# Parallel attention and top-2 mixture-of-experts layer with layer norms

A Trainium2 kernel in raw Bass, and a series of changes to it. Each change is traced through the code, then its result is given.

Tokens are processed in blocks of 512; each trip of the engine loops runs the expert layer of block `i` while the attention of block `i + 1` is prepared. The tensor engine issues score units into `s_ps`, weighted values into `up_ps` and expert products into `up_ps` and `y_ps`; the scalar engine does `Exp` and `Gelu`, the vector engine splits, reduces and accumulates, and the pool engine makes `h_lo`, `xres` and the final result. The sync engine's `block_moves` re-lays `q_hl`, `k_hl`, the maxima, the gates and `o_sb` through DRAM scratch such as `q_dram` and `o_dram`. All buffers are fixed, and everything across engines or DMAs is ordered by counting semaphores, whose thresholds grow with the block number once the setup is done. Constants such as `MAX0`, `NORM_AT`, `WO_AT` and `LAG` set at which of the 32 steps of a trip each piece is issued.

## The inputs

The reference program's inputs, by name, type and shape:

~~~text
L0_attn_x: float32 [32, 256, 128]
L0_attn_Wq: float32 [128, 128]
L0_attn_bq: float32 [128]
L0_attn_Wk: float32 [128, 128]
L0_attn_bk: float32 [128]
L0_attn_Wv: float32 [128, 128]
L0_attn_bv: float32 [128]
L0_attn_Wl: float32 [128, 128]
L0_attn_bl: float32 [128]
L0_attn_Wo: float32 [128, 128]
L0_attn_bo: float32 [128]
L0_ffn_gate_w: float32 [128, 8]
L0_ffn_gate_b: float32 [8]
L0_ffn_w1: float32 [8, 128, 512]
L0_ffn_b1: float32 [8, 512]
L0_ffn_w2: float32 [8, 512, 128]
L0_ffn_b2: float32 [8, 128]
L0_ffn_ln_g: float32 [128]
L0_ffn_ln_b: float32 [128]
~~~

## The kernel

This version passes the check below.

~~~python
from contextlib import ExitStack
import numpy as np
import concourse.bass as bass
from concourse import mybir
from concourse.alu_op_type import AluOpType as ALU
F32 = mybir.dt.float32
F32R = mybir.dt.float32r
ACT = mybir.ActivationFunctionType
AX = mybir.AxisListType
P = 128
D = 128
SEQ = 256
BLK = 512
T = BLK // P
H = 16
HD = D // H
PL = H // 4
E = 8
FF = 512
FC = FF // P
NCH = E * FC
EPS = 1e-5
TEMP = 0.9
SCALE = 1.0 / float(np.sqrt(HD))
RING = 10
HRING = 4
LAG = 8
PSLOTS = 2
UNITS = H
MAX0 = 10
NORM_AT = 5
WO_AT = 8
MT_AT = 28
STAGE = 6
DOWN_AT = (-1, -1, -1, 0, 1, 2, 3, 4)
GT_AT = 1
ACCT_AT = 6
XT_AT = 8
QK_AT = 11
UP0_AT = 13
def build(nc, x, wq, bq, wk, bk, wv, bv, wl, wlp, bl, blp, wo, bo, gate_w, gate_b, w1, b1t, w2, b2t,
          ln_g, ln_b, out):
    NB = x.shape[0] * x.shape[1] // BLK
    x_blk = x.rearrange("(b s) (p u) d -> b p s (u d)", s=2, u=2)
    out_blk = out.rearrange("(b s) (p u) d -> b p s (u d)", s=2, u=2)
    with ExitStack() as ctx:
        def sb(name, shape, dt=F32):
            return ctx.enter_context(nc.sbuf_tensor(name, shape, dt))
        def ps(name, shape):
            return ctx.enter_context(nc.psum_tensor(name, shape, F32))
        def sem(name):
            return ctx.enter_context(nc.semaphore(name))
        q_dram = nc.dram_tensor("q_dram", [4, 32, PL, BLK], F32).ap()
        k_dram = nc.dram_tensor("k_dram", [4, 32, PL, BLK], F32).ap()
        m_dram = nc.dram_tensor("m_dram", [4, PL, BLK], F32).ap()
        g_dram = nc.dram_tensor("g_dram", [E, BLK], F32).ap()
        o_dram = nc.dram_tensor("o_dram", [4, 32, PL, BLK], F32).ap()
        w1_hi, w1_lo = sb("w1_hi", [P, NCH, P], F32R), sb("w1_lo", [P, NCH, P], F32R)
        w2_hi, w2_lo = sb("w2_hi", [P, NCH, P], F32R), sb("w2_lo", [P, NCH, P], F32R)
        wq_hi, wq_lo = sb("wq_hi", [P, D], F32R), sb("wq_lo", [P, D], F32R)
        wk_hi, wk_lo = sb("wk_hi", [P, D], F32R), sb("wk_lo", [P, D], F32R)
        wv_hi, wv_lo = sb("wv_hi", [P, D], F32R), sb("wv_lo", [P, D], F32R)
        gw_hi, gw_lo = sb("gw_hi", [P, E], F32R), sb("gw_lo", [P, E], F32R)
        wo_sb = sb("wo_sb", [P, D])
        cols = sb("cols", [P, 4])
        bv_col = sb("bv_col", [P, 1])
        b1_sb = sb("b1_sb", [P, NCH])
        b2_sb = sb("b2_sb", [P, E])
        gb_bc = sb("gb_bc", [P, E])
        v_bias = sb("v_bias", [P, D])
        res_bias = sb("res_bias", [P, D])
        lng_bc = sb("lng_bc", [P, D])
        ident = sb("ident", [P, P])
        gw_raw = sb("gw_raw", [P, E])
        before = sb("before", [P, E, E])
        pause = sb("pause", [P, 1])
        half = sb("half", [P, T])
        x_sb = sb("x_sb", [P, T, D])
        stats, mv, vare, rstd = sb("stats", [P, T, 6]), sb("mv", [P, T, 2]), sb("vare", [P, T]), sb("rstd", [P, T])
        xn = sb("xn", [P, T, D])
        xT_next = sb("xT_next", [P, 2, BLK], F32R)
        xT = sb("xT", [P, 2, BLK], F32R)
        Qs, Ks = sb("Qs", [P, PL, BLK], F32R), sb("Ks", [P, PL, BLK], F32R)
        V1 = sb("V1", [P, T, H, 2 * HD])
        mx = sb("mx", [P, T, H])
        mT = sb("mT", [H, BLK], F32R)
        prob = sb("prob", [P, PSLOTS, 2, BLK])
        o_sb = sb("o_sb", [P, PL, BLK])
        num, den = sb("num", [P, BLK]), sb("den", [P, BLK])
        xres, base = sb("xres", [P, T, D]), sb("base", [P, T, D])
        z, gexp, gate = sb("z", [P, T, E]), sb("gexp", [P, T, E]), sb("gate", [P, T, E])
        keep, gmax, gsum = sb("keep", [P, T, E]), sb("gmax", [P, T]), sb("gsum", [P, T])
        cmp_a, cmp_b = sb("cmp_a", [P, T, E, E]), sb("cmp_b", [P, T, E, E])
        gT = sb("gT", [E, BLK])
        G = sb("G", [P, E, BLK])
        h = sb("h", [P, HRING, BLK])
        h_hi, h_lo = sb("h_hi", [P, RING, BLK], F32R), sb("h_lo", [P, RING, BLK], F32R)
        q_hl, k_hl = h_hi[:, STAGE:STAGE + 2, :], h_hi[:, STAGE + 2:STAGE + 4, :]
        y_g, accT = sb("y_g", [P, BLK]), sb("accT", [P, BLK])
        stats2, mv2, vare2, rstd2 = sb("stats2", [P, T, 6]), sb("mv2", [P, T, 2]), sb("vare2", [P, T]), sb("rstd2", [P, T])
        fin = sb("fin", [P, T, D])
        up_ps = ps("up_ps", [P, 2, BLK])
        y_ps = ps("y_ps", [P, 2, BLK])
        s_ps = ps("s_ps", [P, 2, 2, BLK])
        a_ps, b_ps = y_ps[:, 0, :], y_ps[:, 1, :]
        mT_ps = s_ps[0:H, 0, 0, :]
        w_in = sem("w_in")
        stage_in = [sem("stage_in0"), sem("stage_in1")]
        stage_used = sem("stage_used")
        small_ready = sem("small_ready")
        const_ready = sem("const_ready")
        dve_const = sem("dve_const")
        w_hi_done = sem("w_hi_done")
        setup_pe = sem("setup_pe")
        x_in = sem("x_in")
        ln1_step = sem("ln1_step")
        rstd_ready = sem("rstd_ready")
        xn_ready = sem("xn_ready")
        xres_ready = sem("xres_ready")
        xT_ps_ready = sem("xT_ps_ready")
        xT_step = sem("xT_step")
        qkvg_ps = sem("qkvg_ps")
        strips_set = sem("strips_set")
        strips_stored = sem("strips_stored")
        qk_split = sem("qk_split")
        v_ready = sem("v_ready")
        z_step = sem("z_step")
        keep_step = sem("keep_step")
        qk_stored = sem("qk_stored")
        qk_loaded = sem("qk_loaded")
        scores_ready = sem("scores_ready")
        max_done = sem("max_done")
        mT_ps_ready = sem("mT_ps_ready")
        mT_ready = sem("mT_ready")
        m_stored = sem("m_stored")
        m_loaded = sem("m_loaded")
        exp_done = sem("exp_done")
        av_done = sem("av_done")
        o_out = sem("o_out")
        o_stored = sem("o_stored")
        o_loaded = sem("o_loaded")
        norm_step = sem("norm_step")
        wo_ps_ready = sem("wo_ps_ready")
        base_ready = sem("base_ready")
        gexp_ready = sem("gexp_ready")
        gate_step = sem("gate_step")
        gT_ps_ready = sem("gT_ps_ready")
        gT_ready = sem("gT_ready")
        g_stored = sem("g_stored")
        g_loaded = sem("g_loaded")
        xT_moved = sem("xT_moved")
        up_done = sem("up_done")
        gelu_done = sem("gelu_done")
        lo_done = sem("lo_done")
        down_done = sem("down_done")
        acc_step = sem("acc_step")
        accT_ps_ready = sem("accT_ps_ready")
        ln2_step = sem("ln2_step")
        rstd2_ready = sem("rstd2_ready")
        fin_step = sem("fin_step")
        out_done = sem("out_done")
        W_SMALL = 16 * 18
        LN1, LN2, ZST, KEEP, GST, NORM = 3, 4, 3, 6, 4, 2
        ACC = 2 * E
        def unit(n):
            return n // 4, n % 2 * 2, n // 2 % 2
        def has_max_unit(n):
            return MAX0 <= n < MAX0 + UNITS
        w1_v = w1.rearrange("e d f -> d e f")
        w2_v = w2.rearrange("e (c p) d -> p (e c) d", p=P)
        halves = [w1_v[:, 0:4, :], w1_v[:, 4:8, :], w2_v[:, 0:16, :], w2_v[:, 16:32, :]]
        block = ctx.enter_context(nc.Block())
        @block.sync
        def _(sp):
            for dst, src in ((cols[:, 0:1], bq), (cols[:, 1:2], bk), (cols[:, 2:3], blp), (bv_col[:, :], bv),
                             (xn[:, 0, :], wq), (xn[:, 1, :], wk), (xn[:, 2, :], wv), (xn[:, 3, :], wl),
                             (xres[:, 0, :], wlp), (wo_sb[:, :], wo), (gw_raw[:, :], gate_w), (b1_sb[:, :], b1t),
                             (b2_sb[:, :], b2t), (gb_bc[:, :], gate_b.partition_broadcast(P)),
                             (xres[:, 1, :], bl.partition_broadcast(P)), (res_bias[:, :], bo.partition_broadcast(P)),
                             (xres[:, 2, :], ln_b.partition_broadcast(P)), (lng_bc[:, :], ln_g.partition_broadcast(P))):
                sp.dma_start(dst, src).then_inc(w_in, 16)
            sp.dma_start(x_sb[:, :, :].rearrange("p (s u) d -> p s (u d)", s=2), x_blk[0]).then_inc(x_in, 16)
            for n in range(2):
                sp.dma_start(G[:, 4 * n:4 * n + 4, :], halves[n]).then_inc(stage_in[n], 16)
            def store_qk():
                for dram, t, src in ((q_dram, q_hl, (0, 0, 1)), (k_dram, k_hl, (0, 1, 0))):
                    for c in range(3):
                        sp.dma_start(dram[:, 8 * c:8 * c + 8, :, :].rearrange("j r g n -> (r g) j n"),
                                     t[:, src[c], :].bitcast(F32)).then_inc(qk_stored, 16)
            def load_qk():
                sp.dma_start(Qs[:, :, :].bitcast(F32), q_dram.rearrange("j r g n -> (j r) g n")).then_inc(qk_loaded, 16)
                sp.dma_start(Ks[:, :, :].bitcast(F32), k_dram.rearrange("j r g n -> (j r) g n")).then_inc(qk_loaded, 16)
            def block_moves(b, x_next, first=False, last=False):
                s = (lambda v: v) if isinstance(b, int) else sp.snap
                w_split, w_qks, w_max = s(b * 4 + 8), s(b * 96 + 192), s(b + 1)
                w_16, w_scores = s(b * 16 + 16), s(b * 2 * UNITS + 2 * UNITS)
                w_olast = s(b * 4 + 4)
                w_acc, w_up, w_xt = s(b * ACC), s(b * NCH), s(b * 2 + 2)
                sp.wait_ge(mT_ready, w_max)
                sp.dma_start(m_dram.rearrange("j g n -> (j g) n"), mT[:, :].bitcast(F32)).then_inc(m_stored, 16)
                sp.wait_ge(m_stored, w_16)
                sp.dma_start(Qs[24:P:32, :, :].bitcast(F32), m_dram).then_inc(m_loaded, 16)
                sp.wait_ge(xn_ready, w_max)
                sp.wait_ge(xres_ready, w_max)
                sp.dma_start(x_sb[:, :, :].rearrange("p (s u) d -> p s (u d)", s=2), x_next).then_inc(x_in, 16)
                if not first:
                    sp.wait_ge(up_done, w_up)
                else:
                    sp.wait_ge(xT_step, w_xt)
                sp.dma_start(xT[:, :, :].bitcast(F32), xT_next[:, :, :].bitcast(F32)).then_inc(xT_moved, 16)
                sp.wait_ge(gT_ready, w_max)
                sp.dma_start(g_dram, gT[:, :]).then_inc(g_stored, 16)
                sp.wait_ge(g_stored, w_16)
                if not first:
                    sp.wait_ge(acc_step, w_acc)
                sp.dma_start(G[:, :, :], g_dram.partition_broadcast(P)).then_inc(g_loaded, 16)
                if not last:
                    sp.wait_ge(qk_split, w_split)
                    store_qk()
                sp.wait_ge(o_out, w_olast)
                sp.dma_start(o_dram.rearrange("j r g n -> (j r) g n"), o_sb[:, :, :]).then_inc(o_stored, 16)
                sp.wait_ge(o_stored, w_16)
                sp.dma_start(num[:, :], o_dram[:, 0:8, :, :].rearrange("j r g n -> (r g) j n")).then_inc(o_loaded, 16)
                sp.dma_start(den[:, :], o_dram[:, 8:16, :, :].rearrange("j r g n -> (r g) j n")).then_inc(o_loaded, 16)
                if not last:
                    sp.wait_ge(qk_stored, w_qks)
                    sp.wait_ge(scores_ready, w_scores)
                    load_qk()
            sp.wait_ge(strips_set, 1)
            sp.dma_start(q_dram.rearrange("j r g n -> (j r) g n"), Ks[:, :, :].bitcast(F32)).then_inc(strips_stored, 16)
            sp.dma_start(k_dram.rearrange("j r g n -> (j r) g n"), Ks[:, :, :].bitcast(F32)).then_inc(strips_stored, 16)
            sp.wait_ge(strips_stored, 32)
            sp.wait_ge(qk_split, 4)
            store_qk()
            sp.wait_ge(qk_stored, 96)
            load_qk()
            block_moves(0, x_blk[1], first=True)
            with sp.Fori(0, NB - 2) as i:
                block_moves(i + 1, x_blk[2:NB][i])
            block_moves(NB - 1, x_blk[NB - 1], last=True)
        @block.gpsimd
        def _(pool):
            nc.gpsimd.memset(ident[:, :], 0.0)
            nc.gpsimd.memset(before[:, :, :], 1.0)
            nc.gpsimd.memset(half[:, :], -0.5).then_inc(const_ready, 1)
            pool.wait_ge(const_ready, 1)
            nc.gpsimd.affine_select(out=ident[:, :], in_=ident[:, :], compare_op=ALU.not_equal, fill=1.0,
                                    base=0, pattern=[[-1, P]], channel_multiplier=1).then_inc(const_ready, 1)
            nc.gpsimd.affine_select(out=before[:, :, :], in_=before[:, :, :], compare_op=ALU.is_gt, fill=0.0,
                                    base=0, pattern=[[1, E], [-1, E]], channel_multiplier=0).then_inc(const_ready, 1)
            pool.wait_ge(const_ready, 3)
            def rstd_of(b):
                pool.wait_ge(ln1_step, b * LN1 + 3)
                nc.gpsimd.tensor_tensor(rstd[:, :], vare[:, :], half[:, :], ALU.pow).then_inc(rstd_ready, 1)
            def residual(b, first):
                if not first:
                    pool.wait_ge(base_ready, b)
                pool.wait_ge(x_in, b * 16 + 16)
                nc.gpsimd.tensor_tensor(xres[:, :, :], x_sb[:, :, :], res_bias[:, :].unsqueeze(1).broadcast_to((P, T, D)),
                                        ALU.add).then_inc(xres_ready, 1)
            def low_part(b, n):
                pool.wait_ge(gelu_done, b * 2 * NCH + 2 * n + 2)
                if n >= RING:
                    pool.wait_ge(down_done, b * NCH + n - RING + 1)
                nc.gpsimd.tensor_tensor(h_lo[:, n % RING, :], h[:, n % HRING, :], h_hi[:, n % RING, :].bitcast(F32),
                                        ALU.subtract).then_inc(lo_done, 1)
            def rstd2_of(b):
                pool.wait_ge(ln2_step, b * LN2 + 3)
                nc.gpsimd.tensor_tensor(rstd2[:, :], vare2[:, :], half[:, :], ALU.pow).then_inc(rstd2_ready, 1)
            def result(b):
                pool.wait_ge(ln2_step, b * LN2 + 4)
                nc.gpsimd.tensor_tensor(fin[:, :, :], fin[:, :, :], lng_bc[:, :].unsqueeze(1).broadcast_to((P, T, D)),
                                        ALU.mult).then_inc(fin_step, 1)
                pool.wait_ge(fin_step, b * 2 + 1)
                nc.gpsimd.tensor_tensor(fin[:, :, :], fin[:, :, :], base[:, :, :], ALU.add).then_inc(fin_step, 1)
            pool.sem_inc(out_done, 16)
            pool.wait_ge(small_ready, 1)
            rstd_of(0)
            residual(0, True)
            rstd_of(1)
            with pool.Fori(0, NB - 1) as i:
                for n in range(NCH):
                    low_part(i, n)
                    if n == WO_AT + 1:
                        residual(i + 1, False)
                rstd_of(i + 2)
                rstd2_of(i)
                result(i)
            for n in range(NCH):
                low_part(NB - 1, n)
            rstd2_of(NB - 1)
            result(NB - 1)
        @block.scalar
        def _(act):
            act.wait_ge(small_ready, 1)
            def gate_exp(b):
                act.wait_ge(z_step, b * ZST + 2)
                nc.scalar.activation(gexp[:, :, :], z[:, :, :], ACT.Exp, scale=1.0 / TEMP).then_inc(gexp_ready, 1)
            def softmax_exp(b, n):
                act.wait_ge(scores_ready, b * 2 * UNITS + UNITS + n + 1)
                if n >= PSLOTS:
                    act.wait_ge(av_done, b * UNITS + n - PSLOTS + 1)
                nc.scalar.activation(prob[:, n % PSLOTS], s_ps[:, n % 2], ACT.Exp, scale=SCALE).then_inc(exp_done, 1)
            def gelu(b, n, stage_free):
                act.wait_ge(up_done, b * NCH + n + 1)
                if n >= HRING:
                    act.wait_ge(lo_done, b * NCH + n - HRING + 1)
                nc.scalar.activation(h[:, n % HRING, :], up_ps[:, n % 2, :], ACT.Gelu, bias=b1_sb[:, n:n + 1]).then_inc(gelu_done, 1)
                if n == STAGE:
                    act.wait_ge(*stage_free)
                if n >= RING:
                    act.wait_ge(down_done, b * NCH + n - RING + 1)
                nc.scalar.activation(h_hi[:, n % RING, :], up_ps[:, n % 2, :], ACT.Gelu, bias=b1_sb[:, n:n + 1]).then_inc(gelu_done, 1)
            def softmax_phase(b):
                gate_exp(b)
                for n in range(UNITS):
                    softmax_exp(b, n)
            def store_out(b):
                act.wait_ge(fin_step, b * 2 + 2)
                act.dma_start(out_blk[b], fin[:, :, :].rearrange("p (s u) d -> p s (u d)", s=2)).then_inc(out_done, 16)
            for n in range(2):
                act.wait_ge(stage_used, n + 1)
                act.dma_start(G[:, 4 * n:4 * n + 4, :].rearrange("p a (b c) -> p (a b) c", c=P),
                              halves[2 + n]).then_inc(stage_in[n], 16)
            softmax_phase(0)
            with act.Fori(0, NB - 1) as i:
                for n in range(NCH):
                    gelu(i, n, (qk_stored, i * 96 + 192))
                softmax_phase(i + 1)
                store_out(i)
            for n in range(NCH):
                gelu(NB - 1, n, (qk_split, NB * 4 + 4))
            store_out(NB - 1)
            act.wait_ge(out_done, 16 * NB + 16)
        @block.vector
        def _(dve):
            def setup():
                count = [0]
                def step(ins):
                    count[0] += 1
                    ins.then_inc(dve_const, 1)
                def stepped():
                    dve.wait_ge(dve_const, count[0])
                nc.vector.memset(Ks[:, :, :].bitcast(F32), -1.0).then_inc(strips_set, 1)
                nc.vector.memset(up_ps[:, :, :], 0.0)
                step(nc.vector.memset(V1[:, :, :, HD:2 * HD], 1.0))
                dve.wait_ge(w_in, W_SMALL)
                step(nc.vector.tensor_copy(base[:, 0, :], bv_col[:, :].broadcast_to((P, D))))
                assert count[0] == 2
                nc.vector.tensor_copy(wq_hi[:, :], xn[:, 0, :])
                step(nc.vector.tensor_copy(gw_hi[:, :], gw_raw[:, :]))
                stepped()
                nc.vector.tensor_tensor(wq_lo[:, :], xn[:, 0, :], wq_hi[:, :].bitcast(F32), ALU.subtract)
                nc.vector.tensor_tensor(gw_lo[:, :], gw_raw[:, :], gw_hi[:, :].bitcast(F32), ALU.subtract)
                nc.vector.tensor_tensor(res_bias[:, :], res_bias[:, :], xres[:, 2, :], ALU.add)
                dve.wait_ge(setup_pe, 1)
                nc.vector.tensor_copy(base[:, 1:3, :], a_ps[:, 0:2 * D].rearrange("p (a b) -> p a b", a=2)).then_inc(dve_const, 1)
                count[0] += 1
                assert count[0] == 4
                dve.wait_ge(setup_pe, 2)
                nc.vector.tensor_copy(wk_hi[:, :], b_ps[:, 0:D])
                step(nc.vector.tensor_copy(wv_hi[:, :], b_ps[:, D:2 * D]))
                stepped()
                nc.vector.tensor_tensor(wk_lo[:, :], b_ps[:, 0:D], wk_hi[:, :].bitcast(F32), ALU.subtract)
                nc.vector.tensor_tensor(wv_lo[:, :], b_ps[:, D:2 * D], wv_hi[:, :].bitcast(F32), ALU.subtract)
                nc.vector.tensor_tensor(v_bias[:, :], b_ps[:, 2 * D:3 * D], xres[:, 1, :], ALU.add)
                nc.vector.tensor_tensor(cols[:, 3:4], b_ps[:, 3 * D:3 * D + 1], cols[:, 2:3], ALU.add).then_inc(small_ready, 1)
                dve.wait_ge(small_ready, 1)
            def split_w(n):
                stage = G[:, 4 * (n % 2):4 * (n % 2) + 4, :].rearrange("p a (b c) -> p (a b) c", c=P)
                hi, lo = ((w1_hi, w1_lo), (w2_hi, w2_lo))[n // 2]
                at = slice(16 * (n % 2), 16 * (n % 2) + 16)
                dve.wait_ge(stage_in[n % 2], 16 * (n // 2) + 16)
                nc.vector.tensor_copy(hi[:, at, :], stage).then_inc(w_hi_done, 1)
                dve.wait_ge(w_hi_done, n + 1)
                nc.vector.tensor_tensor(lo[:, at, :], stage, hi[:, at, :].bitcast(F32), ALU.subtract).then_inc(stage_used, 1)
            def norm_stats(b, src, st, agg, ve, steps, per):
                for t in range(T):
                    last = nc.vector.bn_stats(st[:, t, :], src(t))
                last.then_inc(steps, 1)
                dve.wait_ge(steps, b * per + 1)
                nc.vector.memset(pause[:, :], 0.0)
                for t in range(T):
                    last = nc.vector.bn_aggr(agg[:, t, :], st[:, t, :])
                last.then_inc(steps, 1)
                dve.wait_ge(steps, b * per + 2)
                nc.vector.tensor_scalar(ve[:, :], agg[:, :, 1], EPS, None, ALU.add).then_inc(steps, 1)
            def ln1_stats(b):
                dve.wait_ge(x_in, b * 16 + 16)
                norm_stats(b, lambda t: x_sb[:, t, :], stats, mv, vare, ln1_step, LN1)
            def ln1_apply(b):
                dve.wait_ge(rstd_ready, b + 1)
                for t in range(T):
                    last = nc.vector.tensor_scalar(xn[:, t, :], x_sb[:, t, :], mv[:, t, 0:1], rstd[:, t:t + 1],
                                                   ALU.subtract, ALU.mult)
                last.then_inc(xn_ready, 1)
            def take_xT(b, first):
                dve.wait_ge(xT_ps_ready, b + 1)
                if not first:
                    dve.wait_ge(xT_moved, b * 16)
                nc.vector.tensor_copy(xT_next[:, 0, :], b_ps).then_inc(xT_step, 1)
                dve.wait_ge(xT_step, b * 2 + 1)
                nc.vector.tensor_tensor(xT_next[:, 1, :], b_ps, xT_next[:, 0, :].bitcast(F32),
                                        ALU.subtract).then_inc(xT_step, 1)
            def split_qk(b):
                for m, (ps_, bias, hl) in enumerate(((a_ps, cols[:, 0:1], q_hl), (b_ps, cols[:, 3:4], k_hl))):
                    dve.wait_ge(qkvg_ps, b * 4 + m + 1)
                    nc.vector.tensor_scalar(hl[:, 0, :], ps_, bias, None, ALU.add).then_inc(qk_split, 1)
                    dve.wait_ge(qk_split, b * 4 + 2 * m + 1)
                    nc.vector.scalar_tensor_tensor(hl[:, 1, :], ps_, bias, hl[:, 0, :].bitcast(F32), ALU.add,
                                                   ALU.subtract).then_inc(qk_split, 1)
            def take_v(b, first):
                dve.wait_ge(qkvg_ps, b * 4 + 3)
                nc.vector.tensor_tensor(V1[:, :, :, 0:HD], a_ps.rearrange("p (t h d) -> p t h d", t=T, h=H),
                                        v_bias[:, :].rearrange("p (h d) -> p h d", h=H).unsqueeze(1).broadcast_to((P, T, H, HD)),
                                        ALU.add).then_inc(v_ready, 1)
            def take_logits(b):
                dve.wait_ge(qkvg_ps, b * 4 + 4)
                nc.vector.tensor_tensor(z[:, :, :], b_ps[:, 0:T * E].rearrange("p (t e) -> p t e", t=T),
                                        gb_bc[:, :].unsqueeze(1).broadcast_to((P, T, E)), ALU.add).then_inc(z_step, 1)
                dve.wait_ge(z_step, b * ZST + 1)
                nc.vector.tensor_reduce(gmax[:, :], z[:, :, :], axis=AX.X, op=ALU.max).then_inc(keep_step, 1)
                mine = z[:, :, :].unsqueeze(3).broadcast_to((P, T, E, E))
                other = z[:, :, :].unsqueeze(2).broadcast_to((P, T, E, E))
                nc.vector.tensor_tensor(cmp_a[:, :, :, :], other, mine, ALU.is_equal).then_inc(keep_step, 1)
                nc.vector.tensor_tensor(cmp_b[:, :, :, :], other, mine, ALU.is_gt).then_inc(keep_step, 1)
                dve.wait_ge(keep_step, b * KEEP + 2)
                nc.vector.tensor_tensor(cmp_a[:, :, :, :].rearrange("p t e f -> p t (e f)"),
                                        cmp_a[:, :, :, :].rearrange("p t e f -> p t (e f)"),
                                        before[:, :, :].rearrange("p e f -> p (e f)").unsqueeze(1).broadcast_to((P, T, E * E)),
                                        ALU.mult).then_inc(keep_step, 1)
                dve.wait_ge(keep_step, b * KEEP + 4)
                nc.vector.tensor_tensor(cmp_a[:, :, :, :], cmp_a[:, :, :, :], cmp_b[:, :, :, :], ALU.add).then_inc(keep_step, 1)
                dve.wait_ge(keep_step, b * KEEP + 5)
                nc.vector.tensor_reduce(keep[:, :, :], cmp_a[:, :, :, :], axis=AX.X, op=ALU.add).then_inc(keep_step, 1)
                nc.vector.tensor_tensor(z[:, :, :], z[:, :, :], gmax[:, :].unsqueeze(2).broadcast_to((P, T, E)),
                                        ALU.subtract).then_inc(z_step, 1)
                dve.wait_ge(keep_step, b * KEEP + 6)
                nc.vector.tensor_scalar(keep[:, :, :], keep[:, :, :], 1.5, None, ALU.is_lt).then_inc(z_step, 1)
            def take_max(b, n):
                g, j, s = unit(n)
                dve.wait_ge(scores_ready, b * 2 * UNITS + n + 1)
                heads = slice(4 * j + g, 4 * j + g + 5, 4)
                nc.vector.tensor_reduce(mx[:, 2 * s:2 * s + 2, heads].rearrange("p u j -> p j u"),
                                        s_ps[:, n % 2].rearrange("p j (u k) -> p j u k", u=2),
                                        axis=AX.X, op=ALU.max).then_inc(max_done, 1)
            def take_mT(b, first):
                dve.wait_ge(mT_ps_ready, b + 1)
                if not first:
                    dve.wait_ge(m_stored, b * 16)
                nc.vector.tensor_copy(mT[:, :], mT_ps).then_inc(mT_ready, 1)
            def gates(b):
                dve.wait_ge(gexp_ready, b + 1)
                nc.vector.tensor_tensor(gexp[:, :, :], gexp[:, :, :], keep[:, :, :], ALU.mult).then_inc(gate_step, 1)
                dve.wait_ge(gate_step, b * GST + 1)
                nc.vector.tensor_reduce(gsum[:, :], gexp[:, :, :], axis=AX.X, op=ALU.add).then_inc(gate_step, 1)
                dve.wait_ge(gate_step, b * GST + 2)
                nc.vector.reciprocal(gsum[:, :], gsum[:, :]).then_inc(gate_step, 1)
                dve.wait_ge(gate_step, b * GST + 3)
                nc.vector.tensor_tensor(gate[:, :, :], gexp[:, :, :], gsum[:, :].unsqueeze(2).broadcast_to((P, T, E)),
                                        ALU.mult).then_inc(gate_step, 1)
            def take_gT(b, first):
                dve.wait_ge(gT_ps_ready, b + 1)
                if not first:
                    dve.wait_ge(g_stored, b * 16)
                nc.vector.tensor_copy(gT[:, :], up_ps[0:E, 1, :]).then_inc(gT_ready, 1)
            def take_o(b, g, first):
                dve.wait_ge(av_done, b * UNITS + 4 * g + 4)
                if g == 0 and not first:
                    dve.wait_ge(o_stored, b * 16)
                nc.vector.tensor_copy(o_sb[:, g, :], up_ps[:, g % 2, :]).then_inc(o_out, 1)
            def attn_norm(b):
                dve.wait_ge(o_loaded, b * 32 + 32)
                nc.vector.reciprocal(den[:, :], den[:, :]).then_inc(norm_step, 1)
                dve.wait_ge(norm_step, b * NORM + 1)
                nc.vector.tensor_tensor(num[:, :], num[:, :], den[:, :], ALU.mult).then_inc(norm_step, 1)
            def attn_add(b):
                dve.wait_ge(wo_ps_ready, b + 1)
                dve.wait_ge(xres_ready, b + 1)
                dve.wait_ge(lo_done, b * NCH + 1)
                nc.vector.tensor_tensor(base[:, :, :], b_ps.rearrange("p (t d) -> p t d", t=T), xres[:, :, :],
                                        ALU.add).then_inc(base_ready, 1)
            def gate_y(b, e):
                if e == 0:
                    dve.wait_ge(g_loaded, b * 16 + 16)
                dve.wait_ge(down_done, b * NCH + FC * (e + 1))
                if e >= 2:
                    dve.wait_ge(acc_step, b * ACC + 2 * e - 1)
                dst = accT[:, :] if e == 0 else y_g[:, :]
                nc.vector.scalar_tensor_tensor(dst, y_ps[:, e % 2, :], b2_sb[:, e:e + 1], G[:, e, :], ALU.add, ALU.mult).then_inc(acc_step, 1)
            def add_y(b, e):
                if e == 0:
                    return
                dve.wait_ge(acc_step, b * ACC + 2 * e)
                nc.vector.tensor_tensor(accT[:, :], accT[:, :], y_g[:, :], ALU.add).then_inc(acc_step, 2 if e == E - 1 else 1)
            def ln2_stats(b):
                dve.wait_ge(accT_ps_ready, b + 1)
                norm_stats(b, lambda t: a_ps[:, t * D:(t + 1) * D], stats2, mv2, vare2, ln2_step, LN2)
            def ln2_apply(b):
                dve.wait_ge(rstd2_ready, b + 1)
                dve.wait_ge(out_done, b * 16 + 16)
                for t in range(T):
                    last = nc.vector.tensor_scalar(fin[:, t, :], a_ps[:, t * D:(t + 1) * D], mv2[:, t, 0:1],
                                                   rstd2[:, t:t + 1], ALU.subtract, ALU.mult)
                last.then_inc(ln2_step, 1)
            setup()
            ln1_stats(0)
            ln1_apply(0)
            take_xT(0, True)
            split_qk(0)
            take_v(0, True)
            take_logits(0)
            for n in range(4):
                split_w(n)
            for n in range(UNITS):
                take_max(0, n)
            take_mT(0, True)
            gates(0)
            take_gT(0, True)
            ln1_stats(1)
            ln1_apply(1)
            take_o(0, 0, True)
            take_o(0, 1, True)
            take_xT(1, False)
            take_o(0, 2, True)
            split_qk(1)
            take_o(0, 3, True)
            with dve.Fori(0, NB - 1) as i:
                for n in range(NCH):
                    if n == 1:
                        take_v(i + 1, False)
                        take_logits(i + 1)
                    if n == NORM_AT:
                        attn_norm(i)
                    if n == WO_AT:
                        attn_add(i)
                    if n > LAG and (n - LAG) % FC == 0:
                        gate_y(i, (n - LAG) // FC - 1)
                    if has_max_unit(n):
                        take_max(i + 1, n - MAX0)
                    if n > LAG and (n - LAG) % FC == 0:
                        add_y(i, (n - LAG) // FC - 1)
                    if n == MT_AT:
                        take_mT(i + 1, False)
                gate_y(i, E - 3)
                add_y(i, E - 3)
                gates(i + 1)
                gate_y(i, E - 2)
                add_y(i, E - 2)
                take_gT(i + 1, False)
                ln1_stats(i + 2)
                take_o(i + 1, 0, False)
                gate_y(i, E - 1)
                add_y(i, E - 1)
                ln1_apply(i + 2)
                ln2_stats(i)
                take_o(i + 1, 1, False)
                ln2_apply(i)
                take_xT(i + 2, False)
                take_o(i + 1, 2, False)
                split_qk(i + 2)
                take_o(i + 1, 3, False)
            last_b = NB - 1
            attn_norm(last_b)
            attn_add(last_b)
            for e in range(E):
                gate_y(last_b, e)
                add_y(last_b, e)
            ln2_stats(last_b)
            ln2_apply(last_b)
        @block.tensor
        def _(pe):
            def split_product(dst, w_hi, w_lo, m_hi, m_lo, first=True, last=True):
                nc.tensor.matmul(dst, w_hi, m_hi, start=first, stop=False)
                nc.tensor.matmul(dst, w_lo, m_hi, start=False, stop=False)
                return nc.tensor.matmul(dst, w_hi, m_lo, start=False, stop=last)
            def setup():
                pe.wait_ge(const_ready, 3)
                pe.wait_ge(w_in, W_SMALL)
                nc.tensor.transpose(a_ps[:, 0:D], xn[:, 1, :], ident[:, :])
                nc.tensor.transpose(a_ps[:, D:2 * D], xn[:, 2, :], ident[:, :]).then_inc(setup_pe, 1)
                pe.wait_ge(dve_const, 4)
                nc.tensor.matmul(b_ps[:, 0:D], base[:, 1, :], xres[:, 0, :], start=True, stop=True)
                nc.tensor.matmul(b_ps[:, D:2 * D], base[:, 2, :], xn[:, 3, :], start=True, stop=True)
                nc.tensor.matmul(b_ps[:, 2 * D:3 * D], base[:, 0, :], xn[:, 3, :], start=True, stop=True)
                nc.tensor.matmul(b_ps[:, 3 * D:3 * D + 1], xres[:, 0, :], cols[:, 1:2], start=True, stop=True).then_inc(setup_pe, 1)
                pe.wait_ge(small_ready, 1)
            def make_xT(b, b_ps_used=None):
                if b_ps_used is not None:
                    pe.wait_ge(*b_ps_used)
                pe.wait_ge(xn_ready, b + 1)
                for t in range(T):
                    last = nc.tensor.transpose(b_ps[:, t * P:(t + 1) * P], xn[:, t, :], ident[:, :])
                last.then_inc(xT_ps_ready, 1)
            def make_qk(b, a_ps_used=None):
                pe.wait_ge(xT_step, b * 2 + 2)
                if a_ps_used is not None:
                    pe.wait_ge(*a_ps_used)
                split_product(a_ps, wq_hi[:, :], wq_lo[:, :], xT_next[:, 0, :], xT_next[:, 1, :]).then_inc(qkvg_ps, 1)
                split_product(b_ps, wk_hi[:, :], wk_lo[:, :], xT_next[:, 0, :], xT_next[:, 1, :]).then_inc(qkvg_ps, 1)
            def make_v_logits(b):
                pe.wait_ge(qk_split, b * 4 + 2)
                for t in range(T):
                    tok = slice(t * P, (t + 1) * P)
                    last = split_product(a_ps[:, tok], xT_next[:, 0, tok], xT_next[:, 1, tok], wv_hi[:, :], wv_lo[:, :])
                last.then_inc(qkvg_ps, 1)
                pe.wait_ge(qk_split, b * 4 + 4)
                for t in range(T):
                    tok = slice(t * P, (t + 1) * P)
                    last = split_product(b_ps[:, t * E:(t + 1) * E], xT_next[:, 0, tok], xT_next[:, 1, tok], gw_hi[:, :], gw_lo[:, :])
                last.then_inc(qkvg_ps, 1)
            def max_scores(b, n):
                g, j, s = unit(n)
                if n == 0:
                    pe.wait_ge(qk_loaded, b * 32 + 32)
                if n >= 2:
                    pe.wait_ge(max_done, b * UNITS + n - 1)
                for u in range(2):
                    for d in range(2):
                        rows = slice(32 * (j + d), 32 * (j + d) + 24)
                        last = nc.tensor.matmul(s_ps[:, n % 2, d, u * SEQ:(u + 1) * SEQ],
                                                Qs[rows, g, s * SEQ + u * P:s * SEQ + (u + 1) * P],
                                                Ks[rows, g, s * SEQ:(s + 1) * SEQ], start=True, stop=True)
                last.then_inc(scores_ready, 1)
            def make_mT(b):
                pe.wait_ge(max_done, b * UNITS + UNITS)
                for t in range(T):
                    last = nc.tensor.transpose(mT_ps[:, t * P:(t + 1) * P], mx[:, t, :], ident[:, :])
                last.then_inc(mT_ps_ready, 1)
            def soft_scores(b, n):
                g, j, s = unit(n)
                if n == 0:
                    pe.wait_ge(m_loaded, b * 16 + 16)
                if n >= 2:
                    pe.wait_ge(exp_done, b * UNITS + n - 1)
                for u in range(2):
                    for d in range(2):
                        rows = slice(32 * (j + d), 32 * (j + d) + 25)
                        last = nc.tensor.matmul(s_ps[:, n % 2, d, u * SEQ:(u + 1) * SEQ],
                                                Ks[rows, g, s * SEQ + u * P:s * SEQ + (u + 1) * P],
                                                Qs[rows, g, s * SEQ:(s + 1) * SEQ], start=True, stop=True)
                last.then_inc(scores_ready, 1)
            def weigh(b, n):
                g, j, s = unit(n)
                if n == 4:
                    pe.wait_ge(gT_ready, b + 1)
                if n % 4 == 0 and g >= 2:
                    pe.wait_ge(o_out, b * PL + g - 1)
                pe.wait_ge(exp_done, b * UNITS + n + 1)
                for u in range(2):
                    for d in range(2):
                        rows = slice(32 * (j + d), 32 * (j + d) + 2 * HD)
                        last = nc.tensor.matmul(up_ps[rows, g % 2, s * SEQ:(s + 1) * SEQ], V1[:, 2 * s + u, 4 * (j + d) + g, :],
                                                prob[:, n % PSLOTS, d, u * SEQ:(u + 1) * SEQ], start=u == 0, stop=u == 1)
                last.then_inc(av_done, 1)
            def make_gT(b):
                pe.wait_ge(gate_step, b * GST + 4)
                for t in range(T):
                    last = nc.tensor.transpose(up_ps[0:E, 1, t * P:(t + 1) * P], gate[:, t, :], ident[:, :])
                last.then_inc(gT_ps_ready, 1)
            def attn_out(b, b_ps_used):
                pe.wait_ge(norm_step, b * NORM + 2)
                pe.wait_ge(*b_ps_used)
                for t in range(T):
                    last = nc.tensor.matmul(b_ps[:, t * D:(t + 1) * D], num[:, t * P:(t + 1) * P], wo_sb[:, :],
                                            start=True, stop=True)
                last.then_inc(wo_ps_ready, 1)
            def up(b, n):
                if n == 0:
                    pe.wait_ge(xT_moved, b * 16 + 16)
                if n < 2:
                    pe.wait_ge(o_out, b * PL + PL - 1 + n)
                else:
                    pe.wait_ge(gelu_done, b * 2 * NCH + 2 * n - 2)
                split_product(up_ps[:, n % 2, :], w1_hi[:, n, :], w1_lo[:, n, :], xT[:, 0, :], xT[:, 1, :]).then_inc(up_done, 1)
            def down(b, n, a_ps_used=None):
                e, c = n // FC, n % FC
                pe.wait_ge(lo_done, b * NCH + n + 1)
                if n == 0:
                    pe.wait_ge(*a_ps_used)
                if c == 0 and e == 1:
                    pe.wait_ge(base_ready, b + 1)
                if c == 0 and e >= 2:
                    pe.wait_ge(acc_step, b * ACC + max(1, 2 * (e - 2)))
                split_product(y_ps[:, e % 2, :], w2_hi[:, n, :], w2_lo[:, n, :], h_hi[:, n % RING, :], h_lo[:, n % RING, :],
                              first=c == 0, last=c == FC - 1).then_inc(down_done, 1)
            def make_accT(b):
                pe.wait_ge(acc_step, b * ACC + ACC)
                for t in range(T):
                    last = nc.tensor.transpose(a_ps[:, t * D:(t + 1) * D], accT[:, t * P:(t + 1) * P], ident[:, :])
                last.then_inc(accT_ps_ready, 1)
            def softmax_phase(b, former=None):
                def deferred(n):
                    for m, at in enumerate(DOWN_AT):
                        if at == n and former is not None:
                            down(former, NCH - LAG + m)
                deferred(-1)
                soft_scores(b, 0)
                soft_scores(b, 1)
                for n in range(UNITS):
                    if n + 2 < UNITS:
                        soft_scores(b, n + 2)
                    weigh(b, n)
                    if n == GT_AT:
                        make_gT(b)
                    deferred(n)
                    if former is not None and n == ACCT_AT:
                        make_accT(former)
                    if n == XT_AT:
                        make_xT(b + 1, (z_step, 1) if former is None else None)
                    if n == QK_AT:
                        make_qk(b + 1, (v_ready, 1) if former is None else (ln2_step, former * LN2 + LN2))
                    if n == UP0_AT:
                        if former is None:
                            pe.wait_ge(stage_used, 4)
                        up(b, 0)
            setup()
            make_xT(0)
            make_qk(0)
            make_v_logits(0)
            for n in range(UNITS):
                max_scores(0, n)
            make_mT(0)
            softmax_phase(0)
            with pe.Fori(0, NB - 1) as i:
                for n in range(NCH):
                    if n > 0:
                        up(i, n)
                    if n == 1:
                        make_v_logits(i + 1)
                    if has_max_unit(n):
                        max_scores(i + 1, n - MAX0)
                    if n >= LAG:
                        down(i, n - LAG, (v_ready, i + 2))
                    if n == WO_AT:
                        attn_out(i, (z_step, i * ZST + ZST + 1))
                    if n == MT_AT:
                        make_mT(i + 1)
                softmax_phase(i + 1, i)
            for n in range(NCH):
                if n > 0:
                    up(NB - 1, n)
                if n == WO_AT:
                    attn_out(NB - 1, (qk_split, NB * 4 + 4))
                if n >= LAG:
                    down(NB - 1, n - LAG, (qk_split, NB * 4 + 2))
            for n in range(NCH - LAG, NCH):
                down(NB - 1, n)
            make_accT(NB - 1)
def kernel(**inputs):
    import concourse.bacc as _bacc
    from concourse import mybir as _mybir
    from concourse.bass_utils import run_bass_kernel_spmd as _run
    a = {n: np.ascontiguousarray(v) for n, v in inputs.items()}
    chan = np.arange(D).reshape(4, PL, HD).transpose(2, 1, 0).reshape(-1)
    laid = {
        "x": a["L0_attn_x"],
        "wq": a["L0_attn_Wq"][:, chan], "bq": a["L0_attn_bq"][chan].reshape(D, 1),
        "wk": a["L0_attn_Wk"], "bk": a["L0_attn_bk"].reshape(D, 1),
        "wv": a["L0_attn_Wv"], "bv": a["L0_attn_bv"].reshape(D, 1),
        "wl": a["L0_attn_Wl"], "wlp": a["L0_attn_Wl"][:, chan],
        "bl": a["L0_attn_bl"], "blp": a["L0_attn_bl"][chan].reshape(D, 1),
        "wo": a["L0_attn_Wo"][chan, :], "bo": a["L0_attn_bo"],
        "gate_w": a["L0_ffn_gate_w"], "gate_b": a["L0_ffn_gate_b"],
        "w1": a["L0_ffn_w1"], "b1t": a["L0_ffn_b1"].reshape(NCH, P).T,
        "w2": a["L0_ffn_w2"], "b2t": a["L0_ffn_b2"].T,
        "ln_g": a["L0_ffn_ln_g"], "ln_b": a["L0_ffn_ln_b"],
    }
    nc = _bacc.Bacc("TRN2", target_bir_lowering=False, num_devices=1)
    arrays, args = {}, []
    for name, v in laid.items():
        v = np.ascontiguousarray(v)
        arrays["in_" + name] = v
        args.append(nc.dram_tensor("in_" + name, v.shape, _mybir.dt.from_np(v.dtype), kind="ExternalInput").ap())
    out = nc.dram_tensor("out", a["L0_attn_x"].shape, _mybir.dt.float32, kind="ExternalOutput").ap()
    build(nc, *args, out)
    r = _run(nc, [arrays], core_ids=[0])
    return r.results[0]["out"]
~~~

## The check

Each version is built for the chip and then run in the instruction-level simulator with its race detector on. The run must end, and the outputs must be finite and agree with the reference within bounds. A version can fail by a data race (a PSUM bank conflict among them), a semaphore race, a deadlock, NaN or inf, wrong values, a read of memory that it has not written, or a refusal by the build. The simulator fills memory that was never written with NaN and refuses most reads of bytes that still belong to an earlier tile.

## Change 1, to the kernel above

~~~diff
--- before.py
+++ after.py
@@ -27,7 +27,7 @@
 LAG = 8
 PSLOTS = 2
 UNITS = H
-MAX0 = 10
+MAX0 = 9
 NORM_AT = 5
 WO_AT = 8
 MT_AT = 28
@@ -127,7 +127,7 @@
         z_step = sem("z_step")
         keep_step = sem("keep_step")
         qk_stored = sem("qk_stored")
-        qk_loaded = sem("qk_loaded")
+        qk_loaded = [sem("qk_loaded0"), sem("qk_loaded1")]
         scores_ready = sem("scores_ready")
         max_done = sem("max_done")
         mT_ps_ready = sem("mT_ps_ready")
@@ -188,13 +188,17 @@
                         sp.dma_start(dram[:, 8 * c:8 * c + 8, :, :].rearrange("j r g n -> (r g) j n"),
                                      t[:, src[c], :].bitcast(F32)).then_inc(qk_stored, 16)
             def load_qk():
-                sp.dma_start(Qs[:, :, :].bitcast(F32), q_dram.rearrange("j r g n -> (j r) g n")).then_inc(qk_loaded, 16)
-                sp.dma_start(Ks[:, :, :].bitcast(F32), k_dram.rearrange("j r g n -> (j r) g n")).then_inc(qk_loaded, 16)
+                for side, planes in enumerate((slice(0, PL // 2), slice(PL // 2, PL))):
+                    for strips, dram in ((Qs, q_dram), (Ks, k_dram)):
+                        sp.dma_start(strips[:, planes, :].bitcast(F32),
+                                     dram[:, :, planes, :].rearrange("j r g n -> (j r) g n")).then_inc(qk_loaded[side], 16)
+            def store_o(planes):
+                sp.dma_start(o_dram[:, :, planes, :].rearrange("j r g n -> (j r) g n"), o_sb[:, planes, :]).then_inc(o_stored, 16)
             def block_moves(b, x_next, first=False, last=False):
                 s = (lambda v: v) if isinstance(b, int) else sp.snap
                 w_split, w_qks, w_max = s(b * 4 + 8), s(b * 96 + 192), s(b + 1)
                 w_16, w_scores = s(b * 16 + 16), s(b * 2 * UNITS + 2 * UNITS)
-                w_olast = s(b * 4 + 4)
+                w_ohalf, w_olast, w_o2 = s(b * 4 + 2), s(b * 4 + 4), s(b * 32 + 32)
                 w_acc, w_up, w_xt = s(b * ACC), s(b * NCH), s(b * 2 + 2)
                 sp.wait_ge(mT_ready, w_max)
                 sp.dma_start(m_dram.rearrange("j g n -> (j g) n"), mT[:, :].bitcast(F32)).then_inc(m_stored, 16)
@@ -214,12 +218,14 @@
                 if not first:
                     sp.wait_ge(acc_step, w_acc)
                 sp.dma_start(G[:, :, :], g_dram.partition_broadcast(P)).then_inc(g_loaded, 16)
+                sp.wait_ge(o_out, w_ohalf)
+                store_o(slice(0, PL // 2))
                 if not last:
                     sp.wait_ge(qk_split, w_split)
                     store_qk()
                 sp.wait_ge(o_out, w_olast)
-                sp.dma_start(o_dram.rearrange("j r g n -> (j r) g n"), o_sb[:, :, :]).then_inc(o_stored, 16)
-                sp.wait_ge(o_stored, w_16)
+                store_o(slice(PL // 2, PL))
+                sp.wait_ge(o_stored, w_o2)
                 sp.dma_start(num[:, :], o_dram[:, 0:8, :, :].rearrange("j r g n -> (r g) j n")).then_inc(o_loaded, 16)
                 sp.dma_start(den[:, :], o_dram[:, 8:16, :, :].rearrange("j r g n -> (r g) j n")).then_inc(o_loaded, 16)
                 if not last:
@@ -467,7 +473,7 @@
             def take_o(b, g, first):
                 dve.wait_ge(av_done, b * UNITS + 4 * g + 4)
                 if g == 0 and not first:
-                    dve.wait_ge(o_stored, b * 16)
+                    dve.wait_ge(o_stored, b * 32)
                 nc.vector.tensor_copy(o_sb[:, g, :], up_ps[:, g % 2, :]).then_inc(o_out, 1)
             def attn_norm(b):
                 dve.wait_ge(o_loaded, b * 32 + 32)
@@ -612,7 +618,9 @@
             def max_scores(b, n):
                 g, j, s = unit(n)
                 if n == 0:
-                    pe.wait_ge(qk_loaded, b * 32 + 32)
+                    pe.wait_ge(qk_loaded[0], b * 32 + 32)
+                if n == UNITS // 2:
+                    pe.wait_ge(qk_loaded[1], b * 32 + 32)
                 if n >= 2:
                     pe.wait_ge(max_done, b * UNITS + n - 1)
                 for u in range(2):
~~~

The change loads `Qs` and `Ks` in two plane halves with one `qk_loaded` semaphore each, stores `o_sb` in two halves, and starts the max units one step earlier. Two things are to be checked: whether every plane that `max_scores` reads is covered by a `qk_loaded` wait already passed, and whether the `o_stored` thresholds in `block_moves` and `take_o` count both half stores of each block.

`unit(n)` gives plane `n // 4`, so units 0 to 7 read planes 0 and 1, and units 8 to 15 read planes 2 and 3. Each half is one `Qs` and one `Ks` load, 32 increments per block on its own semaphore. `max_scores` waits for `b * 32 + 32` on `qk_loaded[0]` at unit 0 and on `qk_loaded[1]` at unit 8. `soft_scores` comes behind `make_mT` and `m_loaded`, past both waits. The next loads stand behind `sp.wait_ge(scores_ready, w_scores)`, all 32 units of the block, so no plane changes under a read.

Each half store adds 16 to `o_stored`, 32 per block. `w_o2` is `b * 32 + 32`, both stores of block `b`, and `take_o` waits for `b * 32`, both stores of every earlier block, before it rewrites `o_sb`. The first half waits for two `take_o` copies, which precede the `split_qk` that sync awaits next. The next block's half store needs `take_o(b + 1, 1)`, issued after `attn_norm(b)` waited for `o_loaded`, so `o_dram` has been read. The max units now run at steps 9 to 24: unit 0 comes after `attn_out` of step 8, and `gate_y(i, e)` at vector step `4e + 12` needs `down` of tensor step `4e + 11`, where the unit ahead of it needs `take_max` of vector step `4e + 9`, so no cycle of waits forms.

Verdict: it passes the check.

Result: the version passed the check.

## Change 2, on top of change 1

~~~diff
--- before.py
+++ after.py
@@ -27,7 +27,7 @@
 LAG = 8
 PSLOTS = 2
 UNITS = H
-MAX0 = 9
+MAX0 = 10
 NORM_AT = 5
 WO_AT = 8
 MT_AT = 28
@@ -224,8 +224,8 @@
                     sp.wait_ge(qk_split, w_split)
                     store_qk()
                 sp.wait_ge(o_out, w_olast)
-                store_o(slice(PL // 2, PL))
-                sp.wait_ge(o_stored, w_o2)
+                sp.dma_start(o_dram.rearrange("j r g n -> (j r) g n"), o_sb[:, :, :]).then_inc(o_stored, 16)
+                sp.wait_ge(o_stored, w_16)
                 sp.dma_start(num[:, :], o_dram[:, 0:8, :, :].rearrange("j r g n -> (r g) j n")).then_inc(o_loaded, 16)
                 sp.dma_start(den[:, :], o_dram[:, 8:16, :, :].rearrange("j r g n -> (r g) j n")).then_inc(o_loaded, 16)
                 if not last:
~~~

The change moves `MAX0` back to 10 and replaces the second half store of `o_sb` with a full store followed by a wait for `w_16`. Two things are to be checked: whether the two stores that write planes 0 and 1 of `o_dram` are ordered, and whether `o_stored` at `w_16` means that all of the block's data has landed before `num` and `den` are loaded.

`store_o(slice(0, PL // 2))` writes planes 0 and 1 of `o_dram` once `o_out` reaches `w_ohalf`. Sync then waits on `qk_split`, issues `store_qk()`, waits for `o_out` at `w_olast` and issues the full store, which writes planes 0 to 3. In block 0 no wait on `o_stored` stands before it, and `o_out` and `qk_split` count vector instructions that do not wait for the half store. Both stores leave on one queue, and the Trainium skill's DMA page states that a later descriptor there may finish its write before an earlier one; sharing the queue does not order the two writes, a wait on the completion semaphore does. The two writes of planes 0 and 1 therefore race. They carry the same `o_sb` bytes, so this overlap alone would not harm a chip.

The block adds 32 to `o_stored`, but `w_16` is `b * 16 + 16`. In block 0 the half store alone can supply 16, and in block 1 the awaited 32 is already there, so `num` and `den` can read planes 2 and 3 before they land. That second fault does harm, but its wait comes after the racing store is issued.

Verdict: it fails with a data race.

Result: the version failed with a data race.

~~~text
RaceCondition: Single-core race (core 0)
WRITE(o_dram) without proper synchronization with prior op WRITE(o_dram) that updates o_stored to 16, but this WRITE only waited on o_stored >= 0. Both are SDMA packets (numbered per (queue, engine) ring, over the whole run, in the order their producers registered them): prior is packets on HWDGE queue of SP (qSPDynamicHW) engines 0,1,2,3,4,5,6,7,8,9,10,11,12,13,14,15 (#39 on engine 0); current is packets on HWDGE queue of SP (qSPDynamicHW) engines 0,1,2,3,4,5,6,7,8,9,10,11,12,13,14,15 (#46 on engine 0): same ring (engine 0), but no packet from #39 up to (not including) #46 carries DMB or WB,  [cut]
[cut]
~~~

## Change 3, on top of change 1

~~~diff
--- before.py
+++ after.py
@@ -232,6 +232,9 @@
                     sp.wait_ge(qk_stored, w_qks)
                     sp.wait_ge(scores_ready, w_scores)
                     load_qk()
+                sp.wait_ge(o_stored, w_16)
+                sp.dma_start(num[:, :], o_dram[:, 0:8, :, :].rearrange("j r g n -> (r g) j n")).then_inc(o_loaded, 16)
+                sp.dma_start(den[:, :], o_dram[:, 8:16, :, :].rearrange("j r g n -> (r g) j n")).then_inc(o_loaded, 16)
             sp.wait_ge(strips_set, 1)
             sp.dma_start(q_dram.rearrange("j r g n -> (j r) g n"), Ks[:, :, :].bitcast(F32)).then_inc(strips_stored, 16)
             sp.dma_start(k_dram.rearrange("j r g n -> (j r) g n"), Ks[:, :, :].bitcast(F32)).then_inc(strips_stored, 16)
~~~

The change adds, at the end of every `block_moves`, a wait on `o_stored` and a second pair of loads from `o_dram` into `num` and `den`. Two things are to be checked: whether the `o_loaded` threshold in `attn_norm` matches the increments made per block, and whether the added loads are ordered against the in-place writes of `attn_norm` and the reads of `num` in `attn_out`.

`block_moves` in the version it starts from issues one `num` and one `den` load, 32 increments of `o_loaded` per block. The added pair makes it 64, while `attn_norm` still waits for `b * 32 + 32`. In block 0 that count can mix both pairs, and in block 1 the awaited 64 is already supplied by block 0. The threshold no longer identifies a block's loads.

`attn_norm` rewrites `den` and `num` in place and `attn_out` reads `num`. The sync engine waits on neither `norm_step` nor `wo_ps_ready` before the added loads, so they can overwrite normalised values.

Every one of these faults involves the added pair, and at its issue in block 0 it already collides with the first pair. Between the two `num` loads, sync waits for `qk_stored`, for `scores_ready`, and for `o_stored` at 16, which has already passed 32. None of these counts depends on `o_loaded`, since `attn_norm(0)` comes later, in the vector loop. The Trainium skill's DMA page says that sharing a queue does not order two writes. The two writes of `num` are unordered, a data race.

Verdict: it fails with a data race.

Result: the version failed with a data race.

~~~text
RaceCondition: Single-core race (core 0)
WRITE(num) without proper synchronization with prior op WRITE(num) that updates o_loaded to 16, but this WRITE only waited on o_loaded >= 0. Both are SDMA packets (numbered per (queue, engine) ring, over the whole run, in the order their producers registered them): prior is packets on HWDGE queue of SP (qSPDynamicHW) engines 0,1,2,3,4,5,6,7,8,9,10,11,12,13,14,15 (#47 on engine 0); current is packets on HWDGE queue of SP (qSPDynamicHW) engines 0,1,2,3,4,5,6,7,8,9,10,11,12,13,14,15 (#53 on engine 0): same ring (engine 0), but no packet from #47 up to (not including) #53 carries DMB or WB, and a  [cut]
[cut]
~~~
